# A change to a kernel

A Trainium2 kernel in raw Bass. Each change is traced through the code before it is run; then its result is given, and at the end why.

## The inputs

From the reference program:

~~~python
kernel_name = 'mk_prb_d1_jaxref_r8_7f3f34'
~~~

The reference program's inputs, by name, type and shape:

~~~text
L0_attn_X: float32 [8, 512, 128]
L0_attn_W_q: float32 [128, 128]
L0_attn_W_k: float32 [32, 128]
L0_attn_W_v: float32 [32, 128]
L0_attn_W_o: float32 [128, 128]
L0_ffn_centroids: float32 [8, 128]
L0_ffn_gamma: float32 [8, 128]
L0_ffn_beta: float32 [8, 128]
L0_ffn_W1: float32 [8, 512, 128]
L0_ffn_b1: float32 [8, 512]
L0_ffn_W2: float32 [8, 128, 512]
L0_ffn_b2: float32 [8, 128]
~~~

## The kernel

This version passes the check below. Parts that the changes do not touch are left out, as marked.

~~~python
from contextlib import ExitStack
import numpy as np
import concourse.bass as bass
from concourse import mybir
F32 = mybir.dt.float32
BF16 = mybir.dt.bfloat16
I32 = mybir.dt.int32
ALU = mybir.AluOpType
ACT = mybir.ActivationFunctionType
AX = mybir.AxisListType.X
P = 128
NB = 8
NI = 4
NK = NB * NI
S = 512
D = 128
NH = 16
NG = 4
E = 8
F = 512
EPS = 1e-5
SCALE = 1.0 / float(np.sqrt(np.float32(8)))
NT = (NK * P + E * (P - 1)) // P
ROW = 1168
C_W1, C_W2, C_G, C_B, C_B1, C_B2 = 0, 512, 1024, 1025, 1026, 1040
K_ID, K_TRI, K_ONE, K_COS, K_SIN, K_MASK = 0, 128, 256, 512, 768, 1177
K_IE, K_IE8, K_J, K_T, K_P, K_Z, K_TOK = 1024, 1032, 1040, 1072, 1112, 1113, 1145
KW = 1177 + 512
XW = D + 2
NY = NK * P + NT * P
SPLIT = [(a, c) for a in range(3) for c in range(3)]
MROW = 96
class Flow:
    ENGINES = ("sync", "gpsimd", "scalar", "tensor", "vector")
    def __init__(self, nc, ctx):
        self.nc, self.ctx = nc, ctx
        self.queue = {e: [] for e in self.ENGINES}
        self.count, self.sems = {}, {}
        self.waited = {e: {} for e in self.ENGINES}
    def mark(self, sem, step):
        if sem not in self.sems:
            self.sems[sem] = self.ctx.enter_context(self.nc.semaphore(sem))
            self.count[sem] = 0
        self.count[sem] += step
        return sem, self.count[sem]
    def wait(self, eng, after):
        for m in after:
            if m is not None and self.waited[eng].get(m[0], 0) < m[1]:
                self.waited[eng][m[0]] = m[1]
                self.queue[eng].append(lambda e, s=self.sems[m[0]], v=m[1]: e.wait_ge(s, v))
    def do(self, eng, fn, after=(), sem=None, step=1):
        self.wait(eng, after)
        if sem is None:
            self.queue[eng].append(fn)
            return None
        m = self.mark(sem, step)
        self.queue[eng].append(lambda e, s=self.sems[sem]: fn(e).then_inc(s, step))
        return m
    def dma(self, eng, fn, after=(), sem=None):
        return self.do(eng, fn, after, sem, 16)
    def run(self, block):
        for name in self.ENGINES:
            def body(e, q=self.queue[name]):
                for f in q:
                    f(e)
            (block.sync if name == "sync" else block.gpsimd if name == "gpsimd" else block.scalar if name == "scalar"
             else block.tensor if name == "tensor" else block.vector)(body)
def build(nc, X_d, wq_d, wkv_d, wo_d, cen_d, tab_d, cst_d, out_d):
    with ExitStack() as ctx:
        fl = Flow(nc, ctx)
        do, dma = fl.do, fl.dma
        def sb(name, shape, dt=F32):
            return ctx.enter_context(nc.sbuf_tensor(name, shape, dt))
        def ps(name, shape, dt=F32):
            return ctx.enter_context(nc.psum_tensor(name, shape, dt))
        def dram(name, shape, dt=F32):
            return nc.dram_tensor(name, shape, dt, kind="Internal").ap()
        xs_d = dram("xs_d", (NT * P, XW))
        ys_d = dram("ys_d", (NY, D))
        qd = [dram(f"qd{b}", (P, 3, S), BF16) for b in range(NB)]
        kd = [dram(f"kd{b}", (32, 3, S), BF16) for b in range(NB)]
        cst = sb("cst", [P, KW])
        idf = cst[:, K_ID:K_ID + P]
        idb = sb("idb", [P, P], BF16)
        trib = sb("trib", [P, P], BF16)
        oneb = sb("oneb", [P, P], BF16)
        cosT = cst[:, K_COS:K_COS + 256].rearrange("p (i c) -> p i c", i=NI)
        sinT = cst[:, K_SIN:K_SIN + 256].rearrange("p (i c) -> p i c", i=NI)
        wq = sb("wq", [P, P])
        wkv = sb("wkv", [P, 64])
        wo = sb("wo", [P, P])
        cen = sb("cen", [P, E])
        X = sb("X", [P, NK, D])
        xh = sb("xh", [P, NK, XW])
        xr = sb("xr", [P, NK, D])
        rt = sb("rt", [P, NI, 64])
        xnT = sb("xnT", [P, S])
        xrT = sb("xrT", [P, S])
        qp = sb("qp", [P, 1, 3, S], BF16)
        kp = sb("kp", [32, 1, 3, S], BF16)
        qr = sb("qr", [P, S])
        kr = sb("kr", [32, S])
        Qop = sb("Qop", [P, 2, NH, S], BF16)
        Kop = sb("Kop", [P, 2, NG, S], BF16)
        V = sb("V", [P, NK, NG, 32])
        PT = [sb(f"PT{i}", [P, 4 * 1280]) for i in range(2)]
        st1, st2 = sb("st1", [P, NK, 6]), sb("st2", [P, NK, 6])
        mv1, mv2 = sb("mv1", [P, NK, 2]), sb("mv2", [P, NK, 2])
        rs1, rs2 = sb("rs1", [P, NK]), sb("rs2", [P, NK])
        mx = sb("mx", [P, 2, NI, 4])
        nm = sb("nm", [P, 2, NI, 2, 4], BF16)
        mT = sb("mT", [8, 2, S], BF16)
        O = sb("O", [P, 2, S])
        rden = sb("rden", [P, 2, NI, 4])
        att = sb("att", [P, 2, NI, D])
        attT = sb("attT", [P, S])
        xrf = xr[:, :, :].rearrange("p k d -> p (k d)")
        wt = [sb(f"wt{i}", [P, ROW])[:, :] for i in range(2)] + [xrf[:, 0:ROW]]
        xt = [sb(f"xt{i}", [P, XW])[:, :] for i in range(2)] + [xrf[:, ROW:ROW + XW]]
        tid = sb("tid", [P, 3], I32)
        hT = sb("hT", [P, 2, P])
# ... lines 122 to 134 left out
        MX = [ps(f"MX{i}", [P, 512]) for i in range(2)]
        SC = [ps(f"SC{i}", [P, 512]) for i in range(2)]
        PV = ps("PV", [P, 512])
        MI = [ps(f"MI{i}", [P, 512]) for i in range(3)]
        banks = {"next": 0, "free": [[], [], []], "held": [False] * 3}
        pending = []
        clock = [0]
        def later(slots, fn):
            if clock[0] == 0:
                fn()
            else:
                pending.append((clock[0] + slots, len(pending), fn))
        def tick():
            clock[0] += 1
            while any(p[0] <= clock[0] for p in pending):
                first_pending()
        def first_pending():
            p = min(pending, key=lambda x: x[0])
            pending.remove(p)
            p[2]()
        def misc():
            k = banks["next"] % 3
            banks["next"] += 1
            while banks["held"][k]:
                first_pending()
            banks["held"][k] = True
            return k
        def release(k, mark):
            banks["held"][k] = False
            banks["free"][k] = [mark]
        mi_free = banks["free"]
        x_in = []
        for b in range(NB):
            x_in.append(dma("sync", lambda e, b=b: e.dma_start(
                X[:, NI * b:NI * b + NI, :], X_d[b].rearrange("(i p) d -> p i d", p=P)), sem=f"l_x{b}"))
            if b == 0:
                l_c = dma("sync", lambda e: e.dma_start(cst[:, :], cst_d), sem="l_cst")
                for t, s in ((cen, cen_d), (wq, wq_d), (wkv, wkv_d), (wo, wo_d)):
                    l_w = dma("sync", lambda e, t=t, s=s: e.dma_start(t[:, :], s), sem="l_w")
        consts = None
        for t, k in ((idb, K_ID), (trib, K_TRI), (oneb, K_ONE)):
            consts = do("scalar", lambda e, t=t, k=k: e.activation(t[:, :], cst[:, k:k + P], ACT.Copy),
                        [l_c], "consts")
        z_v0 = do("gpsimd", lambda e: e.memset(V[:, 0:NI, :, :], 1.0), sem="clr")
        z_k, z_q = [], []
        for u in range(2):
            z = do("gpsimd", lambda e, u=u: e.memset(Kop[:, u, :, :].bitcast(F32), 0.0), sem="clr")
            z_k.append(do("gpsimd", lambda e, u=u: e.memset(Kop[MROW:MROW + 2, u, :, :], 1.0), [z], "clr"))
            z_q.append(do("gpsimd", lambda e, u=u: e.memset(Qop[:, u, :, :].bitcast(F32), 0.0), [z_k[u]], "clr"))
        z_v = do("gpsimd", lambda e: e.memset(V[:, NI:NK, :, :], 1.0), sem="clr")
        blank = PT[1][:, 0:NT * XW].rearrange("p (t d) -> p t d", t=NT)
        z = do("gpsimd", lambda e: e.memset(blank, 0.0), sem="clr")
        z = do("gpsimd", lambda e: e.tensor_scalar(
            blank[:, :, D], cst[:, K_T:K_T + NT], float(P), cst[:, K_P:K_P + 1], ALU.mult, ALU.add), [z, l_c], "clr")
        z = do("gpsimd", lambda e: e.tensor_scalar(blank[:, :, D], blank[:, :, D], float(NK * P), None, ALU.add),
               [z], "clr")
        zero_x = dma("sync", lambda e: e.dma_start(xs_d.rearrange("(t p) d -> p t d", p=P), blank), [z], "zx")
        do("gpsimd", lambda e: e.memset(xh[:, :, D + 1], 0.0), sem="clr")
        z_tok = do("gpsimd", lambda e: e.tensor_copy(xh[:, :, D], cst[:, K_TOK:K_TOK + NK]), sem="clr")
        st = {}
        def stats(which, b0, b1):
            dst, mv = (st1, mv1) if which == 1 else (st2, mv2)
            ks = range(NI * b0, NI * b1)
            for k in ks:
                src = X[:, k, :] if which == 1 else xh[:, k, 0:D]
                a = do("vector", lambda e, k=k, src=src: e.bn_stats(dst[:, k, :], src),
                       [x_in[k // NI] if which == 1 else st["n", k // NI]], "v_ln")
            for k in ks:
                a2 = do("vector", lambda e, k=k: e.bn_aggr(mv[:, k, :], dst[:, k, :]), [a], "v_ln")
            if which == 1:
                invert(1, b0, b1, a2)
            st["mv", which] = a2
        def invert(which, b0, b1, after):
            mv, rs = (mv1, rs1) if which == 1 else (mv2, rs2)
            r = rs[:, NI * b0:NI * b1]
            a = do("vector", lambda e: e.tensor_scalar(r, mv[:, NI * b0:NI * b1, 1], EPS, None, ALU.add), [after],
                   "v_ln")
            a = do("scalar", lambda e: e.activation(r, r, ACT.Sqrt), [a], "a_ln")
            a = do("vector", lambda e: e.reciprocal(r, r), [a], "v_ln")
            for b in range(b0, b1):
                st["rs", which, b] = a
        def stats2(b):
            stats(2, b, b + 1)
        def rstd2():
            invert(2, 0, NB, st["mv", 2])
        def norm(b):
            for k in range(NI * b, NI * b + NI):
                st["n", b] = do("vector", lambda e, k=k: e.tensor_scalar(
                    xh[:, k, 0:D], X[:, k, :], mv1[:, k, 0:1], rs1[:, k:k + 1], ALU.subtract, ALU.mult),
                    [st["rs", 1, b]], "v_ln")
        def residual(b):
            k0 = NI * b
            st["xs", b] = do("gpsimd", lambda e: e.tensor_tensor(
                X[:, k0:k0 + NI, :], X[:, k0:k0 + NI, :], xh[:, k0:k0 + NI, 0:D], ALU.add), [st["n", b]], "g_xs")
        def renorm(b):
            for k in range(NI * b, NI * b + NI):
                st["h", b] = do("vector", lambda e, k=k: e.tensor_scalar(
                    xh[:, k, 0:D], xh[:, k, 0:D], mv2[:, k, 0:1], rs2[:, k:k + 1], ALU.subtract, ALU.mult),
                    [st["rs", 2, b], st["r", b], st["xs", b], st["xnTp", b]], "v_xh")
        def router_in(b):
            k0, m = NI * b, misc()
            for i in range(NI):
                t = do("tensor", lambda e, i=i: e.transpose(MI[m][:, i * P:i * P + P], xh[:, k0 + i, 0:D], idf),
                       [l_c, st["n", b]] + mi_free[m], "p_xnT")
            st["xnTp", b] = t
            def read():
                st["xnTc"] = do("scalar", lambda e: e.activation(xnT[:, :], MI[m][:, :], ACT.Copy),
                                [t, st.get("xnT")], "a_xnT")
                release(m, st["xnTc"])
            later(1, read)
        def router(b):
# ... lines 246 to 250 left out
            st["xnT"] = t
            def read():
                st["sc"] = do("vector", lambda e: e.tensor_copy(
                    sc[:, k0:k0 + NI, :], MI[m][:, 0:NI * E].rearrange("p (i c) -> p i c", i=NI)), [t], "v_sc")
                release(m, st["sc"])
# ... lines 256 to 269 left out
        def project_in(b):
            m = misc()
            for i in range(NI):
                t = do("tensor", lambda e, i=i: e.transpose(MI[m][:, i * P:i * P + P], xr[:, NI * b + i, :], idf),
                       [l_c, st["r", b]] + mi_free[m], "p_xrT")
            st["xrTp", b] = t
            def read():
                st["xrTc"] = do("scalar", lambda e: e.activation(xrT[:, :], MI[m][:, :], ACT.Copy),
                                [t, st.get("xrT")], "a_xrT")
                release(m, st["xrTc"])
            later(1, read)
        def project_v(b):
            k0, m = NI * b, misc()
            for i in range(NI):
                t = do("tensor", lambda e, i=i: e.matmul(MI[m][:, i * 32:i * 32 + 32], xrT[:, i * P:i * P + P],
                                                         wkv[:, 32:64], start=True, stop=True),
                       [st["xrTc"], l_w] + mi_free[m], "p_q")
            st["xrT"] = t
            def read():
                st["V", b] = do("vector", lambda e: e.tensor_copy(
                    V[:, k0:k0 + NI, :, 0:8], MI[m][:, 0:P].rearrange("p (i g d) -> p i g d", i=NI, g=NG)),
                    [t, z_v0 if b == 0 else z_v], "v_v")
                release(m, st["V", b])
            later(1, read)
        def project(b, key):
            u, m = 0, misc()
            w, part, rem, n, dst = (wq[:, :], qp, qr, P, qd[b]) if key == "q" else (wkv[:, 0:32], kp, kr, 32, kd[b])
            src = MI[m]
            t = do("tensor", lambda e: e.matmul(src[0:n, :], w, xrT[:, :], start=True, stop=True),
                   [st["xrTc"], l_w] + mi_free[m], "p_q")
            st["xrT"] = t
            def part0():
                a = do("scalar", lambda e: e.activation(part[0:n, u, 0, :], src[0:n, :], ACT.Copy),
                       [t, st.get((key, u))], "a_sp")
                later(1, lambda: rest1(a))
            def rest1(a):
                v = do("vector", lambda e: e.tensor_tensor(rem[0:n, :], src[0:n, :], part[0:n, u, 0, :], ALU.subtract),
                       [a, st.get((key, "r"))], "v_sp")
                release(m, v)
                later(1, lambda: part1(v))
            def part1(v):
                a = do("scalar", lambda e: e.activation(part[0:n, u, 1, :], rem[0:n, :], ACT.Copy), [v], "a_sp")
                later(1, lambda: part2(a))
            def part2(a):
                v = do("vector", lambda e: e.tensor_tensor(part[0:n, u, 2, :], rem[0:n, :], part[0:n, u, 1, :],
                                                           ALU.subtract), [a], "v_sp")
                st[key, "r"] = v
                st[key, u] = dma("sync", lambda e: e.dma_start(dst, part[0:n, u, :, :]), [v], f"st_{key}{u}")
            later(1, part0)
        def operands(b):
            u = b % 2
            free = [z_k[u], z_q[u]] + [st.get(("scored", b - 2, g)) for g in range(NG)]
            for r, (a, c) in enumerate(SPLIT):
                dma("sync", lambda e, r=r, a=a: e.dma_start(
                    Qop[8 * r:8 * r + 8, u, :, :], qd[b][:, a, :].rearrange("(h d) t -> d h t", d=8)),
                    [st["q", 0]] + free, f"ld_op{u}")
                st["op", b] = dma("sync", lambda e, r=r, c=c: e.dma_start(
                    Kop[8 * r:8 * r + 8, u, :, :], kd[b][:, c, :].rearrange("(g d) t -> d g t", d=8)),
                    [st["k", 0]], f"ld_op{u}")
        def route():
            seq = lambda fn, after=(), eng="vector": do(eng, fn, list(after), "v_rt")
            bc = lambda a: a.unsqueeze(2).to_broadcast([P, NK, E])
            kc = lambda o, n: cst[:, o:o + n]
            a = seq(lambda e: e.tensor_reduce(smx[:, :], sc[:, :, :], AX, ALU.max), [st["sc"], l_c])
            x = do("scalar", lambda e: e.activation(ea[:, :], smx[:, :], ACT.Exp, scale=-1.0), [a], "a_al")
            a = seq(lambda e: e.tensor_tensor(eq[:, :, :], sc[:, :, :], bc(smx[:, :]), ALU.is_equal), [a])
            a = seq(lambda e: e.scalar_tensor_tensor(
# ... lines 337 to 377 left out
        def weights(t):
            st["wt", t] = dma("gpsimd", lambda e: e.indirect_dma_start(
                out=wt[t % 3], out_offset=None, in_=tab_d,
                in_offset=bass.IndirectOffsetOnAxis(ap=widx[:, t:t + 1], axis=0)),
                [st["widx"], st.get(("y", t - 3)), st["xrTp", 2]], f"ld_wt{t % 3}")
        def scatter(k):
            st["scat"] = dma("gpsimd", lambda e: e.indirect_dma_start(
                out=xs_d, out_offset=bass.IndirectOffsetOnAxis(ap=posi[:, k:k + 1], axis=0),
                in_=xh[:, k, :], in_offset=None),
                [st["pos"], zero_x, z_tok, st["h", k // NI]], "scat")
        def load_tile(t):
            st["xt", t] = dma("sync", lambda e: e.dma_start(xt[t % 3], xs_d[t * P:t * P + P, :]),
                              [st["scat"], st.get(("xT", t - 3)), st.get(("tid", t - 3)), st["xrTp", 2]], f"ld_xt{t % 3}")
        def ffn_in(t):
# ... lines 392 to 395 left out
            w = wt[t % 3]
            def read():
                st["hT", t] = do("vector", lambda e: e.tensor_scalar(
                    hT[:, t % 2, :], MI[m][:, 0:P], w[:, C_G:C_G + 1], w[:, C_B:C_B + 1], ALU.mult, ALU.add),
                    [p, st["wt", t], st.get(("h", t - 2, "mm"))], "v_hT")
                release(m, st["hT", t])
                st["tid", t] = do("vector", lambda e: e.tensor_copy(
                    tid[:, t % 3:t % 3 + 1], xt[t % 3][:, D:D + 1]), [st.get(("yst", t - 3))], "v_tid")
            later(1, read)
        def ffn_up(t):
# ... lines 406 to 410 left out
            st["h", t, "mm"] = p
            def read():
                for c in range(4):
                    a = do("scalar", lambda e, c=c: e.activation(
                        h1[:, t % 2, c, :], MI[m][:, c * P:c * P + P], ACT.Relu, bias=w[:, C_B1 + c:C_B1 + c + 1]),
                        [p, st.get(("ymm", t - 2))], "a_h")
                release(m, a)
                st["hh", t] = a
            later(1, read)
        def ffn_down(t):
# ... lines 421 to 425 left out
            st["ymm", t] = p
            def read():
                st["y", t] = do("vector", lambda e: e.tensor_tensor(
                    yt[:, t % 2, :], MI[m][:, 0:D], w[:, C_B2:C_B2 + D], ALU.add),
                    [p, st.get(("yst", t - 2))], "v_y")
                release(m, st["y", t])
            later(1, read)
        def ffn_out(t):
            st["yst", t] = dma("gpsimd", lambda e: e.indirect_dma_start(
                out=ys_d, out_offset=bass.IndirectOffsetOnAxis(ap=tid[:, t % 3:t % 3 + 1], axis=0),
                in_=yt[:, t % 2, :], in_offset=None), [st["y", t], st["tid", t]], f"st_y{t % 2}")
            if t + 3 < NT:
                weights(t + 3)
                load_tile(t + 3)
        mxn, scn = [0], [0]
        mx_free, sc_free = [None, None], [None, None]
        def max_units(n):
            b, g = n // NG, n % NG
            u, q = b % 2, n % 2
            def unit(i, hs):
                def emit():
                    k = mxn[0] % 2
                    mxn[0] += 1
                    w = (i + 1) * P
                    for j, h in enumerate(hs):
                        t = do("tensor", lambda e, j=j, h=h: e.matmul(
                            MX[k][:, j * w:j * w + w], Qop[0:MROW, u, 4 * g + h, i * P:i * P + P],
                            Kop[0:MROW, u, g, 0:w], start=True, stop=True), [st["op", b], mx_free[k]], "p_mx")
                    for j, h in enumerate(hs):
                        a = do("vector", lambda e, j=j, h=h: e.tensor_tensor_reduce(
                            MX[k][:, j * w:j * w + w], MX[k][:, j * w:j * w + w], cst[:, K_MASK + S - w:K_MASK + S], 1.0, -3e38,
                            ALU.add, ALU.max, mx[:, q, i, h:h + 1]), [t, st.get(("nm", n - 2))], "v_mx")
                    mx_free[k] = st["mx", n] = a
                return emit
            return ([unit(3, [h]) for h in range(4)] + [unit(2, [h]) for h in range(4)]
                    + [unit(1, [0, 1]), unit(1, [2, 3]), unit(0, [0, 1, 2, 3])])
        def max_split(n):
            q = n % 2
            a = do("vector", lambda e: e.tensor_scalar(nm[:, q, :, 0, :], mx[:, q, :, :], -1.0, None, ALU.mult),
                   [st["mx", n], st.get(("mTp", n - 2))], "v_nm")
            st["nm", n] = do("vector", lambda e: e.scalar_tensor_tensor(
                out=nm[:, q, :, 1, :], in0=mx[:, q, :, :], scalar=-1.0, in1=nm[:, q, :, 0, :], op0=ALU.mult,
                op1=ALU.subtract), [a], "v_nm")
        def max_rows(n):
            b, g = n // NG, n % NG
            u, q, m = b % 2, n % 2, misc()
            pt = MI[m][:, :].bitcast(BF16)
            for i in range(NI):
                t = do("tensor", lambda e, i=i: e.transpose(
                    pt[0:8, i * P:i * P + P], nm[:, q, i, :, :].rearrange("p a h -> p (a h)"), idb[:, :]),
                    [st["nm", n]] + mi_free[m], "p_mT")
            st["mTp", n] = t
            def read():
                a = do("scalar", lambda e: e.activation(mT[:, q, :], pt[0:8, 0:S], ACT.Copy),
                       [t, st.get(("m", n - 2))], "a_mT")
                release(m, a)
                for r in range(2):
                    st["m", n] = dma("sync", lambda e, r=r: e.dma_start(
                        Qop[MROW + r:MROW + r + 1, u, 4 * g:4 * g + 4, :], mT[4 * r:4 * r + 4, q, :]),
                        [a, st.get(("scored", b - 2, g)), z_q[u]], f"ld_m{q}")
            later(1, read)
        OFF = [0, 2048, 2048 + 1536, 2048 + 1536 + 1024]
        def score_units(n):
            b, g = n // NG, n % NG
            u, q = b % 2, n % 2
            def unit(j, hs, last):
                def emit():
                    k = scn[0] % 2
                    scn[0] += 1
                    w = S - j * P
                    o = OFF[j] + hs[0] * w
                    t = do("tensor", lambda e: e.matmul(
                        SC[k][:, 0:w * len(hs)].rearrange("p (h s) -> p h s", s=w),
                        Kop[:, u, g, j * P:j * P + P], Qop[:, u, 4 * g + hs[0]:4 * g + hs[0] + len(hs), j * P:S],
                        start=True, stop=True), [st["m", n], st["op", b], sc_free[k]], "p_sc2")
                    st["scored", b, g] = t
                    sc_free[k] = do("scalar", lambda e: e.activation(
                        PT[q][:, o:o + w * len(hs)], SC[k][:, 0:w * len(hs)], ACT.Exp, scale=SCALE),
                        [t, st.get(("pv", n - 2))], "a_ex")
                    if last:
                        blk = PT[q][:, OFF[j]:OFF[j] + 4 * w].rearrange("p (h s) -> p h s", s=w)[:, :, 0:P]
                        st["P", n, j] = do("gpsimd", lambda e: e.affine_select(
                            out=blk, in_=blk, compare_op=ALU.is_ge, fill=0.0, base=0,
                            pattern=[[0, 4], [1, P]], channel_multiplier=-1), [sc_free[k]], "g_mask")
                return emit
            return ([unit(0, [h], h == 3) for h in range(4)] + [unit(1, [h], h == 3) for h in range(4)]
                    + [unit(2, [0, 1], False), unit(2, [2, 3], True), unit(3, [0, 1, 2, 3], True)])
        def pv_units(n):
            b, g = n // NG, n % NG
            q = n % 2
            def unit(j):
                def emit():
                    w = S - j * P
                    for h in range(4):
                        t = do("tensor", lambda e, h=h: e.matmul(
                            PV[32 * h:32 * h + 32, j * P:S], V[:, NI * b + j, g, :],
                            PT[q][:, OFF[j] + h * w:OFF[j] + h * w + w], start=(j == 0), stop=(j == 3),
                            skip_group_check=True),
                            [st["P", n, j], st["V", b], st.get(("O", n - 1))], "p_pv")
                    st["pv", n] = t
                    if j == 3:
                        def read():
                            st["O", n] = do("scalar", lambda e: e.activation(O[:, q, :], PV[:, :], ACT.Copy),
                                            [t, st.get(("Ot", n - 2))], "a_O")
                        later(1, read)
                return emit
            return [unit(j) for j in range(4)]
        def heads(n):
            b, g = n // NG, n % NG
            q, m = n % 2, misc()
            for i in range(NI):
                t = do("tensor", lambda e, i=i: e.transpose(MI[m][:, i * P:i * P + P], O[:, q, i * P:i * P + P], idf),
                       [st["O", n]] + mi_free[m], "p_Ot")
            st["Ot", n] = t
            v = MI[m][:, :].rearrange("p (i h c) -> p i h c", i=NI, h=4)
            def read():
                r = do("vector", lambda e: e.reciprocal(rden[:, q, :, :], v[:, :, :, 8]), [t], "v_rd")
                st["att", b] = do("vector", lambda e: e.tensor_tensor(
                    att[:, b % 2, :, 32 * g:32 * g + 32].rearrange("p i (h d) -> p i h d", h=4), v[:, :, :, 0:8],
                    rden[:, q, :, :].unsqueeze(3).to_broadcast([P, NI, 4, 8]), ALU.mult),
                    [r, st.get(("aT", b - 2))], "v_att")
                release(m, st["att", b])
            later(1, read)
        def mix(b):
            u, m = b % 2, misc()
            for i in range(NI):
                t = do("tensor", lambda e, i=i: e.transpose(MI[m][:, i * P:i * P + P], att[:, u, i, :], idf),
                       [st["att", b]] + mi_free[m], "p_aT")
            st["aT", b] = t
            def read():
                c = do("scalar", lambda e: e.activation(attT[:, :], MI[m][:, :], ACT.Copy), [t, st.get("wo")], "a_aT")
                release(m, c)
                later(1, lambda: product(c))
            def product(c):
                m2 = misc()
                for i in range(NI):
                    t2 = do("tensor", lambda e, i=i: e.matmul(MI[m2][:, i * P:i * P + P], attT[:, i * P:i * P + P],
                                                              wo[:, :], start=True, stop=True),
                            [c, l_w] + mi_free[m2], "p_wo")
                st["wo"] = t2
                later(1, lambda: add(m2, t2))
            def add(m2, t2):
                xv = X[:, NI * b:NI * b + NI, :].rearrange("p i d -> p (i d)")
                st["acc", b] = do("vector", lambda e: e.tensor_tensor(xv, MI[m2][:, :], xv, ALU.add),
                                  [t2, st["xs", b]], "v_acc")
                release(m2, st["acc", b])
            later(1, read)
        def load_y(b):
            st["yg", b] = dma("sync", lambda e: e.dma_start(
                xh[:, NI * b:NI * b + NI, 0:D], ys_d[b * S:b * S + S, :].rearrange("(i p) d -> p i d", p=P)),
                [st["yst", NT - 1], st["yst", NT - 2], st["scat"]], f"ld_yg{b}")
        def finish(b):
            for i in range(NI):
                k = NI * b + i
                a = do("vector", lambda e, k=k, i=i: e.scalar_tensor_tensor(
                    out=X[:, k, :], in0=xh[:, k, 0:D], scalar=alpha[:, k:k + 1], in1=X[:, k, :], op0=ALU.mult,
                    op1=ALU.add), [st["yg", b], st["alpha"], st["acc", b]], "v_fin")
            st["fin", b] = a
            st["out"] = dma("sync", lambda e: e.dma_start(
                out_d[b].rearrange("(i p) d -> p i d", p=P), X[:, NI * b:NI * b + NI, :]), [a], "st_out")
        NS = NB * NG
# ... lines 587 to 592 left out
        project(0, "q")
        project_v(0)
        operands(0)
        stats(1, 1, NB)
        for b in range(1, NB):
            norm(b)
            if b < 3:
                rope(b, "gpsimd")
                residual(b)
        router_in(0)
# ... lines 603 to 605 left out
        def first():
            for t in range(3):
                weights(t)
                load_tile(t)
# ... lines 610 to 619 left out
        def at(r, s, fn, *a):
            side.setdefault((r, s), []).append(lambda: fn(*a))
# ... lines 622 to 644 left out
        FIRST, LAST = 7, NS + 2
        per = len(todo) / (11 * (LAST - FIRST))
        owed = 0.0
        for r in range(NS + 5):
# ... lines 649 to 651 left out
            for s in range(11):
# ... lines 653 to 657 left out
                if s < len(mxu):
                    mxu[s]()
                if s % 3 == 0 and pvu:
                    pvu[s // 3]()
                if s == 2 and 0 <= r - 4 < NS:
                    heads(r - 4)
                if s == 5 and 0 <= r - 4 < NS and (r - 4) % NG == NG - 1:
                    mix((r - 4) // NG)
                for f in side.get((r, s), []):
                    f()
                if r >= FIRST:
                    owed += per
                    while owed >= 1 and todo:
                        todo.pop(0)()
                        owed -= 1
# ... lines 673 to 681 left out
        while todo or pending:
            tick()
            if todo:
                todo.pop(0)()
                if not todo:
                    for b in range(NB):
                        load_y(b)
        for b in range(NB):
            if ("fin", b) not in st:
                finish(b)
        fl.wait("sync", [st["out"], st["yst", NT - 1], st["yst", NT - 2], st["scat"], zero_x,
                         st["q", 0], st["k", 0]])
        fl.run(ctx.enter_context(nc.Block()))
def kernel(**inputs):
    import concourse.bacc as bacc
    from concourse.bass_utils import run_bass_kernel_spmd
    a = {k[3:]: np.asarray(v) for k, v in inputs.items()}
    f32 = np.float32
    tab = np.zeros((E, P, ROW), f32)
    tab[:, :, C_W1:C_W1 + F] = a["ffn_W1"].transpose(0, 2, 1)
    tab[:, :, C_W2:C_W2 + F] = a["ffn_W2"].transpose(0, 2, 1).reshape(E, 4, P, D).transpose(0, 2, 1, 3).reshape(E, P, F)
    tab[:, :, C_G] = a["ffn_gamma"]
    tab[:, :, C_B] = a["ffn_beta"]
    tab[:, :, C_B1:C_B1 + 4] = a["ffn_b1"].reshape(E, 4, P).transpose(0, 2, 1)
    tab[:, :, C_B2:C_B2 + D] = a["ffn_b2"][:, None, :]
    cst = np.zeros((P, KW), f32)
    p = np.arange(P)
    cst[:, K_ID:K_ID + P] = np.eye(P)
    cst[:, K_MASK + S - P:K_MASK + S] = np.where(p[None, :] > p[:, None], -1e30, 0.0)
    cst[:, K_TRI:K_TRI + P] = p[:, None] < p[None, :]
    cst[:, K_ONE:K_ONE + P] = 1.0
    theta = (f32(1.0) / f32(10000.0) ** (np.arange(64, dtype=f32) / f32(64))).astype(f32)
    ang = np.arange(S, dtype=f32)[:, None] * theta[None, :]
    for k, fn in ((K_COS, np.cos), (K_SIN, np.sin)):
        cst[:, k:k + 256] = fn(ang).astype(f32).reshape(NI, P, 64).transpose(1, 0, 2).reshape(P, 256)
    cst[:, K_IE:K_IE + E] = np.arange(E)
    cst[:, K_IE8:K_IE8 + E] = np.arange(E) + 8
    cst[:, K_J:K_J + 32] = np.arange(32) * P
    cst[:, K_T:K_T + NT] = np.arange(NT)
    cst[:, K_P] = p
    cst[:, K_TOK:K_TOK + NK] = np.arange(NK)[None, :] * P + p[:, None]
    arrays = {
        "X": a["attn_X"],
        "wq": a["attn_W_q"].T,
        "wkv": np.concatenate([a["attn_W_k"], a["attn_W_v"]]).T,
        "wo": a["attn_W_o"].T,
        "cen": a["ffn_centroids"].T,
        "tab": tab.reshape(E * P, ROW),
        "cst": cst,
    }
    arrays = {"in_" + k: np.ascontiguousarray(v) for k, v in arrays.items()}
    nc = bacc.Bacc("TRN2", target_bir_lowering=False, num_devices=1)
    args = [nc.dram_tensor(k, v.shape, mybir.dt.from_np(v.dtype), kind="ExternalInput").ap() for k, v in arrays.items()]
    out = nc.dram_tensor("out", (NB, S, D), F32, kind="ExternalOutput").ap()
    build(nc, *args, out)
    r = run_bass_kernel_spmd(nc, [arrays], core_ids=[0])
    return r.results[0]["out"]
~~~

## The check

Each version is built for the chip and then run in the instruction-level simulator with its race detector on. The run must end, and the outputs must be finite and agree with the reference within bounds. A version can fail by a data race, a semaphore race, a deadlock, NaN or inf, wrong values, a read of memory that it has not written, or a refusal by the build. The simulator fills memory that was never written with NaN and refuses most reads of bytes that still belong to an earlier tile.

## Change 1, to the kernel above

~~~diff
--- before.py
+++ after.py
@@ -65,7 +65,7 @@
                     f(e)
             (block.sync if name == "sync" else block.gpsimd if name == "gpsimd" else block.scalar if name == "scalar"
              else block.tensor if name == "tensor" else block.vector)(body)
-def build(nc, X_d, wq_d, wkv_d, wo_d, cen_d, tab_d, cst_d, out_d):
+def build(nc, X_d, wq_d, wkv_d, wo_d, cen_d, tab_d, cst_d, pad_d, blank_d, out_d):
     with ExitStack() as ctx:
         fl = Flow(nc, ctx)
         do, dma = fl.do, fl.dma
@@ -77,6 +77,7 @@
             return nc.dram_tensor(name, shape, dt, kind="Internal").ap()
         xs_d = dram("xs_d", (NT * P, XW))
         ys_d = dram("ys_d", (NY, D))
+        od = [dram(f"od{b}", (NG, P, S)) for b in range(NB)]
         qd = [dram(f"qd{b}", (P, 3, S), BF16) for b in range(NB)]
         kd = [dram(f"kd{b}", (32, 3, S), BF16) for b in range(NB)]
         cst = sb("cst", [P, KW])
@@ -96,24 +97,23 @@
         rt = sb("rt", [P, NI, 64])
         xnT = sb("xnT", [P, S])
         xrT = sb("xrT", [P, S])
-        qp = sb("qp", [P, 1, 3, S], BF16)
-        kp = sb("kp", [32, 1, 3, S], BF16)
+        qp = sb("qp", [P, 3, S], BF16)
+        kp = sb("kp", [P, 3, P], BF16)
         qr = sb("qr", [P, S])
-        kr = sb("kr", [32, S])
+        kr = sb("kr", [P, P])
         Qop = sb("Qop", [P, 2, NH, S], BF16)
         Kop = sb("Kop", [P, 2, NG, S], BF16)
         V = sb("V", [P, NK, NG, 32])
         PT = [sb(f"PT{i}", [P, 4 * 1280]) for i in range(2)]
         st1, st2 = sb("st1", [P, NK, 6]), sb("st2", [P, NK, 6])
         mv1, mv2 = sb("mv1", [P, NK, 2]), sb("mv2", [P, NK, 2])
-        rs1, rs2 = sb("rs1", [P, NK]), sb("rs2", [P, NK])
-        mx = sb("mx", [P, 2, NI, 4])
-        nm = sb("nm", [P, 2, NI, 2, 4], BF16)
-        mT = sb("mT", [8, 2, S], BF16)
+        rs1, rs2, nb2 = (sb(n, [P, NK]) for n in ("rs1", "rs2", "nb2"))
+        mx = sb("mx", [P, 2, 4, NI])
+        nm = sb("nm", [P, 2, 2, 4, NI], BF16)
+        mT = sb("mT", [32, 2, P], BF16)
         O = sb("O", [P, 2, S])
-        rden = sb("rden", [P, 2, NI, 4])
-        att = sb("att", [P, 2, NI, D])
-        attT = sb("attT", [P, S])
+        den = sb("den", [P, 2, S])
+        attT = sb("attT", [P, 2, S])
         xrf = xr[:, :, :].rearrange("p k d -> p (k d)")
         wt = [sb(f"wt{i}", [P, ROW])[:, :] for i in range(2)] + [xrf[:, 0:ROW]]
         xt = [sb(f"xt{i}", [P, XW])[:, :] for i in range(2)] + [xrf[:, ROW:ROW + XW]]
@@ -163,34 +163,28 @@
             banks["held"][k] = False
             banks["free"][k] = [mark]
         mi_free = banks["free"]
-        x_in = []
-        for b in range(NB):
-            x_in.append(dma("sync", lambda e, b=b: e.dma_start(
-                X[:, NI * b:NI * b + NI, :], X_d[b].rearrange("(i p) d -> p i d", p=P)), sem=f"l_x{b}"))
-            if b == 0:
-                l_c = dma("sync", lambda e: e.dma_start(cst[:, :], cst_d), sem="l_cst")
-                for t, s in ((cen, cen_d), (wq, wq_d), (wkv, wkv_d), (wo, wo_d)):
-                    l_w = dma("sync", lambda e, t=t, s=s: e.dma_start(t[:, :], s), sem="l_w")
+        def load_x(b):
+            return dma("sync", lambda e: e.dma_start(
+                X[:, NI * b:NI * b + NI, :], X_d[b].rearrange("(i p) d -> p i d", p=P)), sem=f"l_x{b}")
+        def load_pad(u):
+            dma("sync", lambda e: e.dma_start(
+                Kop[72:P, u, :, :].bitcast(F32).rearrange("p g s -> p (g s)"), pad_d[:, 0:1024]), sem=f"pad{u}")
+            return dma("sync", lambda e: e.dma_start(
+                Qop[72:P, u, :, :].bitcast(F32).rearrange("p h s -> p (h s)"), pad_d[:, 1024:5120]), sem=f"pad{u}")
+        x_in = [load_x(0)]
+        l_c = dma("sync", lambda e: e.dma_start(cst[:, :], cst_d), sem="l_cst")
+        for t, s in ((wkv, wkv_d), (wq, wq_d), (cen, cen_d), (wo, wo_d)):
+            l_w = dma("sync", lambda e, t=t, s=s: e.dma_start(t[:, :], s), sem="l_w")
+        x_in += [load_x(1), load_x(2)]
+        pads = [load_pad(0)]
+        x_in += [load_x(b) for b in range(3, NB)]
         consts = None
         for t, k in ((idb, K_ID), (trib, K_TRI), (oneb, K_ONE)):
             consts = do("scalar", lambda e, t=t, k=k: e.activation(t[:, :], cst[:, k:k + P], ACT.Copy),
                         [l_c], "consts")
-        z_v0 = do("gpsimd", lambda e: e.memset(V[:, 0:NI, :, :], 1.0), sem="clr")
-        z_k, z_q = [], []
-        for u in range(2):
-            z = do("gpsimd", lambda e, u=u: e.memset(Kop[:, u, :, :].bitcast(F32), 0.0), sem="clr")
-            z_k.append(do("gpsimd", lambda e, u=u: e.memset(Kop[MROW:MROW + 2, u, :, :], 1.0), [z], "clr"))
-            z_q.append(do("gpsimd", lambda e, u=u: e.memset(Qop[:, u, :, :].bitcast(F32), 0.0), [z_k[u]], "clr"))
-        z_v = do("gpsimd", lambda e: e.memset(V[:, NI:NK, :, :], 1.0), sem="clr")
-        blank = PT[1][:, 0:NT * XW].rearrange("p (t d) -> p t d", t=NT)
-        z = do("gpsimd", lambda e: e.memset(blank, 0.0), sem="clr")
-        z = do("gpsimd", lambda e: e.tensor_scalar(
-            blank[:, :, D], cst[:, K_T:K_T + NT], float(P), cst[:, K_P:K_P + 1], ALU.mult, ALU.add), [z, l_c], "clr")
-        z = do("gpsimd", lambda e: e.tensor_scalar(blank[:, :, D], blank[:, :, D], float(NK * P), None, ALU.add),
-               [z], "clr")
-        zero_x = dma("sync", lambda e: e.dma_start(xs_d.rearrange("(t p) d -> p t d", p=P), blank), [z], "zx")
+        z_v = do("gpsimd", lambda e: e.memset(V[:, :, :, :], 1.0), sem="clr")
         do("gpsimd", lambda e: e.memset(xh[:, :, D + 1], 0.0), sem="clr")
-        z_tok = do("gpsimd", lambda e: e.tensor_copy(xh[:, :, D], cst[:, K_TOK:K_TOK + NK]), sem="clr")
+        z_tok = do("gpsimd", lambda e: e.tensor_copy(xh[:, :, D], cst[:, K_TOK:K_TOK + NK]), [l_c], sem="clr")
         st = {}
         def stats(which, b0, b1):
             dst, mv = (st1, mv1) if which == 1 else (st2, mv2)
@@ -211,6 +205,10 @@
                    "v_ln")
             a = do("scalar", lambda e: e.activation(r, r, ACT.Sqrt), [a], "a_ln")
             a = do("vector", lambda e: e.reciprocal(r, r), [a], "v_ln")
+            if which == 2:
+                a = do("vector", lambda e: e.scalar_tensor_tensor(
+                    out=nb2[:, NI * b0:NI * b1], in0=mv[:, NI * b0:NI * b1, 0], scalar=-1.0, in1=r, op0=ALU.mult,
+                    op1=ALU.mult), [a], "v_ln")
             for b in range(b0, b1):
                 st["rs", which, b] = a
         def stats2(b):
@@ -228,9 +226,9 @@
                 X[:, k0:k0 + NI, :], X[:, k0:k0 + NI, :], xh[:, k0:k0 + NI, 0:D], ALU.add), [st["n", b]], "g_xs")
         def renorm(b):
             for k in range(NI * b, NI * b + NI):
-                st["h", b] = do("vector", lambda e, k=k: e.tensor_scalar(
-                    xh[:, k, 0:D], xh[:, k, 0:D], mv2[:, k, 0:1], rs2[:, k:k + 1], ALU.subtract, ALU.mult),
-                    [st["rs", 2, b], st["r", b], st["xs", b], st["xnTp", b]], "v_xh")
+                st["h", b] = do("scalar", lambda e, k=k: e.activation(
+                    xh[:, k, 0:D], xh[:, k, 0:D], ACT.Identity, bias=nb2[:, k:k + 1], scale=rs2[:, k:k + 1]),
+                    [st["rs", 2, b], st["r", b], st["xs", b], st["xnTp", b]], "a_xh")
         def router_in(b):
             k0, m = NI * b, misc()
             for i in range(NI):
@@ -288,44 +286,54 @@
             def read():
                 st["V", b] = do("vector", lambda e: e.tensor_copy(
                     V[:, k0:k0 + NI, :, 0:8], MI[m][:, 0:P].rearrange("p (i g d) -> p i g d", i=NI, g=NG)),
-                    [t, z_v0 if b == 0 else z_v], "v_v")
+                    [t, z_v], "v_v")
                 release(m, st["V", b])
             later(1, read)
         def project(b, key):
-            u, m = 0, misc()
-            w, part, rem, n, dst = (wq[:, :], qp, qr, P, qd[b]) if key == "q" else (wkv[:, 0:32], kp, kr, 32, kd[b])
-            src = MI[m]
-            t = do("tensor", lambda e: e.matmul(src[0:n, :], w, xrT[:, :], start=True, stop=True),
-                   [st["xrTc"], l_w] + mi_free[m], "p_q")
+            m = misc()
+            part, rem, n = (qp, qr, S) if key == "q" else (kp, kr, P)
+            src = MI[m][:, 0:n]
+            if key == "q":
+                t = do("tensor", lambda e: e.matmul(src, wq[:, :], xrT[:, :], start=True, stop=True),
+                       [st["xrTc"], l_w] + mi_free[m], "p_q")
+            else:
+                for c in range(NI):
+                    t = do("tensor", lambda e, c=c: e.matmul(
+                        MI[m][32 * c:32 * c + 32, 0:P], wkv[:, 0:32], xrT[:, c * P:c * P + P], start=True, stop=True),
+                        [st["xrTc"], l_w] + mi_free[m], "p_q")
             st["xrT"] = t
             def part0():
-                a = do("scalar", lambda e: e.activation(part[0:n, u, 0, :], src[0:n, :], ACT.Copy),
-                       [t, st.get((key, u))], "a_sp")
+                a = do("scalar", lambda e: e.activation(part[:, 0, :], src, ACT.Copy), [t, st.get(key)], "a_sp")
                 later(1, lambda: rest1(a))
             def rest1(a):
-                v = do("vector", lambda e: e.tensor_tensor(rem[0:n, :], src[0:n, :], part[0:n, u, 0, :], ALU.subtract),
+                v = do("vector", lambda e: e.tensor_tensor(rem[:, :], src, part[:, 0, :], ALU.subtract),
                        [a, st.get((key, "r"))], "v_sp")
                 release(m, v)
                 later(1, lambda: part1(v))
             def part1(v):
-                a = do("scalar", lambda e: e.activation(part[0:n, u, 1, :], rem[0:n, :], ACT.Copy), [v], "a_sp")
+                a = do("scalar", lambda e: e.activation(part[:, 1, :], rem[:, :], ACT.Copy), [v], "a_sp")
                 later(1, lambda: part2(a))
             def part2(a):
-                v = do("vector", lambda e: e.tensor_tensor(part[0:n, u, 2, :], rem[0:n, :], part[0:n, u, 1, :],
-                                                           ALU.subtract), [a], "v_sp")
+                v = do("vector", lambda e: e.tensor_tensor(part[:, 2, :], rem[:, :], part[:, 1, :], ALU.subtract),
+                       [a], "v_sp")
                 st[key, "r"] = v
-                st[key, u] = dma("sync", lambda e: e.dma_start(dst, part[0:n, u, :, :]), [v], f"st_{key}{u}")
+                if key == "q":
+                    st[key] = dma("sync", lambda e: e.dma_start(qd[b], qp[:, :, :]), [v], "st_q")
+                else:
+                    for c in range(NI):
+                        st[key] = dma("sync", lambda e, c=c: e.dma_start(
+                            kd[b][:, :, c * P:c * P + P], kp[32 * c:32 * c + 32, :, :]), [v], "st_k")
             later(1, part0)
         def operands(b):
             u = b % 2
-            free = [z_k[u], z_q[u]] + [st.get(("scored", b - 2, g)) for g in range(NG)]
+            free = [pads[u]] + [st.get(("scored", b - 2, g)) for g in range(NG)]
             for r, (a, c) in enumerate(SPLIT):
                 dma("sync", lambda e, r=r, a=a: e.dma_start(
                     Qop[8 * r:8 * r + 8, u, :, :], qd[b][:, a, :].rearrange("(h d) t -> d h t", d=8)),
-                    [st["q", 0]] + free, f"ld_op{u}")
+                    [st["q"]] + free, f"ld_op{u}")
                 st["op", b] = dma("sync", lambda e, r=r, c=c: e.dma_start(
                     Kop[8 * r:8 * r + 8, u, :, :], kd[b][:, c, :].rearrange("(g d) t -> d g t", d=8)),
-                    [st["k", 0]], f"ld_op{u}")
+                    [st["k"]] + free, f"ld_op{u}")
         def route():
             seq = lambda fn, after=(), eng="vector": do(eng, fn, list(after), "v_rt")
             bc = lambda a: a.unsqueeze(2).to_broadcast([P, NK, E])
@@ -454,35 +462,34 @@
                     for j, h in enumerate(hs):
                         a = do("vector", lambda e, j=j, h=h: e.tensor_tensor_reduce(
                             MX[k][:, j * w:j * w + w], MX[k][:, j * w:j * w + w], cst[:, K_MASK + S - w:K_MASK + S], 1.0, -3e38,
-                            ALU.add, ALU.max, mx[:, q, i, h:h + 1]), [t, st.get(("nm", n - 2))], "v_mx")
+                            ALU.add, ALU.max, mx[:, q, h, i:i + 1]), [t, st.get(("nm", n - 2))], "v_mx")
                     mx_free[k] = st["mx", n] = a
                 return emit
             return ([unit(3, [h]) for h in range(4)] + [unit(2, [h]) for h in range(4)]
                     + [unit(1, [0, 1]), unit(1, [2, 3]), unit(0, [0, 1, 2, 3])])
         def max_split(n):
             q = n % 2
-            a = do("vector", lambda e: e.tensor_scalar(nm[:, q, :, 0, :], mx[:, q, :, :], -1.0, None, ALU.mult),
+            a = do("vector", lambda e: e.tensor_scalar(nm[:, q, 0, :, :], mx[:, q, :, :], -1.0, None, ALU.mult),
                    [st["mx", n], st.get(("mTp", n - 2))], "v_nm")
             st["nm", n] = do("vector", lambda e: e.scalar_tensor_tensor(
-                out=nm[:, q, :, 1, :], in0=mx[:, q, :, :], scalar=-1.0, in1=nm[:, q, :, 0, :], op0=ALU.mult,
+                out=nm[:, q, 1, :, :], in0=mx[:, q, :, :], scalar=-1.0, in1=nm[:, q, 0, :, :], op0=ALU.mult,
                 op1=ALU.subtract), [a], "v_nm")
         def max_rows(n):
             b, g = n // NG, n % NG
             u, q, m = b % 2, n % 2, misc()
             pt = MI[m][:, :].bitcast(BF16)
-            for i in range(NI):
-                t = do("tensor", lambda e, i=i: e.transpose(
-                    pt[0:8, i * P:i * P + P], nm[:, q, i, :, :].rearrange("p a h -> p (a h)"), idb[:, :]),
-                    [st["nm", n]] + mi_free[m], "p_mT")
-            st["mTp", n] = t
+            t = st["mTp", n] = do("tensor", lambda e: e.transpose(
+                pt[0:32, 0:P], nm[:, q, :, :, :].rearrange("p a h i -> p (a h i)"), idb[:, :]),
+                [st["nm", n], consts] + mi_free[m], "p_mT")
             def read():
-                a = do("scalar", lambda e: e.activation(mT[:, q, :], pt[0:8, 0:S], ACT.Copy),
+                a = do("scalar", lambda e: e.activation(mT[:, q, :], pt[0:32, 0:P], ACT.Copy),
                        [t, st.get(("m", n - 2))], "a_mT")
                 release(m, a)
                 for r in range(2):
                     st["m", n] = dma("sync", lambda e, r=r: e.dma_start(
-                        Qop[MROW + r:MROW + r + 1, u, 4 * g:4 * g + 4, :], mT[4 * r:4 * r + 4, q, :]),
-                        [a, st.get(("scored", b - 2, g)), z_q[u]], f"ld_m{q}")
+                        Qop[MROW + r:MROW + r + 1, u, 4 * g:4 * g + 4, :].rearrange("p h (i s) -> p (h i) s", s=P),
+                        mT[16 * r:16 * r + 16, q, :]),
+                        [a, st.get(("scored", b - 2, g)), pads[u]], f"ld_m{q}")
             later(1, read)
         OFF = [0, 2048, 2048 + 1536, 2048 + 1536 + 1024]
         def score_units(n):
@@ -532,44 +539,34 @@
             return [unit(j) for j in range(4)]
         def heads(n):
             b, g = n // NG, n % NG
-            q, m = n % 2, misc()
-            for i in range(NI):
-                t = do("tensor", lambda e, i=i: e.transpose(MI[m][:, i * P:i * P + P], O[:, q, i * P:i * P + P], idf),
-                       [st["O", n]] + mi_free[m], "p_Ot")
-            st["Ot", n] = t
-            v = MI[m][:, :].rearrange("p (i h c) -> p i h c", i=NI, h=4)
-            def read():
-                r = do("vector", lambda e: e.reciprocal(rden[:, q, :, :], v[:, :, :, 8]), [t], "v_rd")
-                st["att", b] = do("vector", lambda e: e.tensor_tensor(
-                    att[:, b % 2, :, 32 * g:32 * g + 32].rearrange("p i (h d) -> p i h d", h=4), v[:, :, :, 0:8],
-                    rden[:, q, :, :].unsqueeze(3).to_broadcast([P, NI, 4, 8]), ALU.mult),
-                    [r, st.get(("aT", b - 2))], "v_att")
-                release(m, st["att", b])
-            later(1, read)
+            st["Ot", n] = dma("sync", lambda e: e.dma_start(od[b][g], O[:, n % 2, :]), [st["O", n]], f"st_o{n % 2}")
+            if g == NG - 1:
+                u = b % 2
+                for g2 in range(NG):
+                    for c, dst in ((0, attT), (8, den)):
+                        src = od[b][g2].rearrange("(h c) s -> h c s", c=32)[:, c:c + 8, :]
+                        st["att", b] = dma("sync", lambda e, src=src, dst=dst, g2=g2: e.dma_start(
+                            dst[32 * g2:32 * g2 + 32, u, :], src),
+                            [st["Ot", n], st["Ot", n - 1], st.get(("wo", b - 2))], f"ld_att{u}")
         def mix(b):
-            u, m = b % 2, misc()
-            for i in range(NI):
-                t = do("tensor", lambda e, i=i: e.transpose(MI[m][:, i * P:i * P + P], att[:, u, i, :], idf),
-                       [st["att", b]] + mi_free[m], "p_aT")
-            st["aT", b] = t
-            def read():
-                c = do("scalar", lambda e: e.activation(attT[:, :], MI[m][:, :], ACT.Copy), [t, st.get("wo")], "a_aT")
-                release(m, c)
-                later(1, lambda: product(c))
-            def product(c):
-                m2 = misc()
+            u = b % 2
+            r = do("vector", lambda e: e.reciprocal(den[:, u, :], den[:, u, :]), [st["att", b]], "v_att")
+            c = do("vector", lambda e: e.tensor_tensor(attT[:, u, :], attT[:, u, :], den[:, u, :], ALU.mult), [r],
+                   "v_att")
+            def product():
+                m = misc()
                 for i in range(NI):
-                    t2 = do("tensor", lambda e, i=i: e.matmul(MI[m2][:, i * P:i * P + P], attT[:, i * P:i * P + P],
-                                                              wo[:, :], start=True, stop=True),
-                            [c, l_w] + mi_free[m2], "p_wo")
-                st["wo"] = t2
-                later(1, lambda: add(m2, t2))
-            def add(m2, t2):
+                    t = do("tensor", lambda e, i=i: e.matmul(MI[m][:, i * P:i * P + P], attT[:, u, i * P:i * P + P],
+                                                             wo[:, :], start=True, stop=True),
+                           [c, l_w] + mi_free[m], "p_wo")
+                st["wo", b] = t
+                later(1, lambda: add(m, t))
+            def add(m, t):
                 xv = X[:, NI * b:NI * b + NI, :].rearrange("p i d -> p (i d)")
-                st["acc", b] = do("vector", lambda e: e.tensor_tensor(xv, MI[m2][:, :], xv, ALU.add),
-                                  [t2, st["xs", b]], "v_acc")
-                release(m2, st["acc", b])
-            later(1, read)
+                st["acc", b] = do("vector", lambda e: e.tensor_tensor(xv, MI[m][:, :], xv, ALU.add),
+                                  [t, st["xs", b]], "v_acc")
+                release(m, st["acc", b])
+            later(1, product)
         def load_y(b):
             st["yg", b] = dma("sync", lambda e: e.dma_start(
                 xh[:, NI * b:NI * b + NI, 0:D], ys_d[b * S:b * S + S, :].rearrange("(i p) d -> p i d", p=P)),
@@ -593,6 +590,8 @@
         project(0, "q")
         project_v(0)
         operands(0)
+        pads.append(load_pad(1))
+        zero_x = dma("sync", lambda e: e.dma_start(xs_d, blank_d), sem="zx")
         stats(1, 1, NB)
         for b in range(1, NB):
             norm(b)
@@ -661,7 +660,7 @@
                     pvu[s // 3]()
                 if s == 2 and 0 <= r - 4 < NS:
                     heads(r - 4)
-                if s == 5 and 0 <= r - 4 < NS and (r - 4) % NG == NG - 1:
+                if s == 9 and 0 <= r - 4 < NS and (r - 4) % NG == NG - 1:
                     mix((r - 4) // NG)
                 for f in side.get((r, s), []):
                     f()
@@ -690,7 +689,7 @@
             if ("fin", b) not in st:
                 finish(b)
         fl.wait("sync", [st["out"], st["yst", NT - 1], st["yst", NT - 2], st["scat"], zero_x,
-                         st["q", 0], st["k", 0]])
+                         st["q"], st["k"], pads[1]])
         fl.run(ctx.enter_context(nc.Block()))
 def kernel(**inputs):
     import concourse.bacc as bacc
@@ -720,6 +719,10 @@
     cst[:, K_T:K_T + NT] = np.arange(NT)
     cst[:, K_P] = p
     cst[:, K_TOK:K_TOK + NK] = np.arange(NK)[None, :] * P + p[:, None]
+    pad = np.zeros((P - 72, 5120), f32)
+    pad[MROW - 72:MROW - 70, 0:1024].view(np.uint32)[:] = 0x3F803F80
+    blank = np.zeros((NT * P, XW), f32)
+    blank[:, D] = NK * P + np.arange(NT * P)
     arrays = {
         "X": a["attn_X"],
         "wq": a["attn_W_q"].T,
@@ -728,6 +731,8 @@
         "cen": a["ffn_centroids"].T,
         "tab": tab.reshape(E * P, ROW),
         "cst": cst,
+        "pad": pad,
+        "blank": blank,
     }
     arrays = {"in_" + k: np.ascontiguousarray(v) for k, v in arrays.items()}
     nc = bacc.Bacc("TRN2", target_bir_lowering=False, num_devices=1)
~~~

### Trace

1. Hunks in diff order.
- `build` gains `pad_d, blank_d`; DRAM `od{b}` (4,128,512).
- SBUF: `qp`, `kp` [128,3,128], `kr` [128,128], `nb2`, `mx`/`nm` reordered, `mT` [32,2,128], `den`, `attT` [128,2,512]; `rden`, `att` removed.
- Loads: `load_x`, `load_pad` (sems `pad0/1`), `l_w` order; Kop/Qop memsets and the PT[1] blank removed; one V memset; `z_tok` waits `l_c`.
- `invert` writes `nb2`; `renorm` moves to scalar, sem `a_xh`.
- `project`: k goes to four 32-partition blocks, sems `st_q`, `st_k`; `operands` waits pads.
- `max_units`, `max_split`, `max_rows`: index order, one transpose.
- `heads`/`mix`: DRAM bounce, sems `st_o0/1`, `ld_att0/1`; mix moves to s==9.
- `pads[1]` and `zero_x` after `operands(0)`; the final wait; host arrays.

2. Space per partition: kp 3072 to 768, kr 2048 to 512, mT 2048 to 512, att -4096, rden -128, den +4096, attT +2048, nb2 +128. The net is -3328 bytes, so space closes.

3. Does every row of Kop/Qop have a writer before reading? Operands fill 9*8 = 72 rows, 0..71. The pad fills 72..127: Kop `[56,4,256]` f32 is 1024 words, Qop is 4096, and the sum is 5120 columns of `pad_d`. Host rows 24 and 25 of `pad` are 96 and 97, set to 0x3F803F80, which is bf16 1.0 twice. The rest is zero. This matches the removed memsets.

4. Order of the pads. `operands(b)` puts `pads[u]` into `free` on the sync queue before each load, so `st["op", b]` implies the pad landed. Pad waits are for 32, both DMAs of that semaphore; the Trainium skill's DMA page says only the full count means the data landed. `max_rows` writes rows 96 and 97 after `pads[u]`. `pads[1]` is appended before the round loop, where `operands(1)` and n=4 occur. Closed.

5. Removed gpsimd work. The `l_c` wait that stood in front of the blank computation now stands at `z_tok`, so later gpsimd reads of cst still come after it. `clr` is 1 for V, 2 for column D+1, 3 for `z_tok`; waiting for 3 covers all. `project_v` waits `z_v` for every b. PT[1] has no early user left. `zero_x` is bound before any scatter in the rounds, and scatter waits for it. NT = 5112//128 = 39; blank is (4992,130) with column D = 4096 + row, equal to the removed t*128+p+4096.

6. `l_w` is the last mark, 64, so the order of the four loads does not matter. Each `x_in` has its own semaphore. Closed.

7. renorm: rs*x + (-mean*rs) equals the old form up to rounding. `nb2` is computed after the reciprocal on `v_ln` and becomes `st["rs", 2, b]`, which renorm waits for. Both pointer operands are [128,1] SBUF. Readers of xh are covered by the waits on r, xs and xnTp; the stats read is covered through rs2. Scatter waits on `st["h"]`, now `a_xh`. ACT arithmetic is legal on SBUF.

8. project k: four matmuls of M=32 write partitions 0, 32, 64, 96, columns 0..127 of one bank. Each `start=True` clears only its own quadrant by the Trainium skill's PSUM page, and different column tiles may share the bank. part0 waits on the last matmul; matmuls complete in order. Later reads follow a, v, a, v, and `release(m, v)` comes after both PSUM reads.

9. k stores: `kp[32c:32c+32]` is [32,3,128] into `kd[b][:, :, 128c:...]`, same shape. `st["k"]` is 64 per block of tokens, cumulative. The next `part0` waits for it before overwriting kp; rem is guarded by `st[key,"r"]`. `operands` waits for the last store. Whether `operands(b)` is emitted after part2(b) depends on lines left out, but the slots of the chain are unchanged.

10. Max path: `mx[:, q, h, i]`, nm flattened a*16+h*4+i. The transpose gives pt[0:32,0:128] bf16, unit step and even length, which the PSUM page accepts. mT rows 16r..16r+15 are (h,i); the destination is 4 heads of 512 split into 16 runs of 128, in (h i) order with step 128. The old call paired [1,4,512] with [4,512]; the new one pairs [1,16,128] with [16,128], the same kind of leading 1. The mT rewrite waits for `("m", n-2)`. `consts` guards idb.

11. heads: n=0 stores O[:,0] into od0[0] after `st["O",0]`. O[:,0] is rewritten by n=2 after `("Ot", 0)`; heads(n) is emitted in round n+4, as before. For b=0, n=3: the loads wait for Ot 3 (`st_o1`=32) and Ot 2 (`st_o0`=32), covering all four stores. Can a later store fill these counts? Stores of n=4 sit behind these waits on sync. In-flight pairs on one semaphore: O of n+2 is written only after Ot n. For the last block, n=31: 256 on each. Closed.

12. att loads: source rows 32h+c for c in 0..7 give values; 8..15 are ones columns of V, thus denominators. Destination row 32g+8h+d equals the row order of wo. Source [4,8,512], destination [32,512]: 16384 elements each, in the same order, with dim 0 carrying partitions on the SBUF side. Would a shape check refuse this? The passing code only shows a differing rank with a size-1 dimension, so this regrouping is not established by it. The Trainium skill does not say. It remains a build risk with no printed line against it.

13. Reuse of attT/den: 8 DMAs, 128 on `ld_att{u}` per block. Block b+2 waits for `("wo", b)`, after the multiply and the reciprocal of b; it is emitted eight rounds later. mix waits the full count.

14. mix at s==9: product at s==10, add at s==0 of the next round. For b=7 that is round 35, then 36, within range(37), and `pending` drains anyhow. `heads` at s==2 of the same round sets `st["att", b]` before mix. finish for earlier blocks may be scheduled in lines left out; it needs `yg`, which follows the expert work. The product's matmuls take `mi_free[m]`, and add releases the bank.

15. Deadlock: every wait names a mark recorded earlier in emission, so each queue entry depends only on earlier entries, sync included. The final wait covers `pads[1]`, `st["q"]` and `st["k"]`.

16. Left out in part: ffn_down, ffn_in, ffn_up, rope, route, router; nothing printed changes their operands.

17. No fault was found. The riskiest access is the attT/den load from `od`, closed for ordering by `[st["Ot", n], st["Ot", n - 1], st.get(("wo", b - 2))]`. What remains is the regrouped DMA shape of step 12. The forecast is a pass.

Verdict before the run: it passes the check (chance of passing: 84 in 100).

### Result

The version passed the check.

## Why change 1 passed

A near version was refused by the build:

~~~text
AssertionError: Cannot rearrange SBTensorHandle or PSumTensorHandle across different partitions
  line 737, in kernel: build(nc, *args, out)
  line 658, in build: heads(r - 4)
  line 542, in heads: o = O[:, q, :].rearrange("(h c) s -> h c s", c=32)
~~~

From that version to this one:

~~~diff
--- before.py
+++ after.py
@@ -78,4 +78,5 @@
         xs_d = dram("xs_d", (NT * P, XW))
         ys_d = dram("ys_d", (NY, D))
+        od = [dram(f"od{b}", (NG, P, S)) for b in range(NB)]
         qd = [dram(f"qd{b}", (P, 3, S), BF16) for b in range(NB)]
         kd = [dram(f"kd{b}", (32, 3, S), BF16) for b in range(NB)]
@@ -539,10 +540,13 @@
         def heads(n):
             b, g = n // NG, n % NG
-            q, u = n % 2, b % 2
-            o = O[:, q, :].rearrange("(h c) s -> h c s", c=32)
-            for c, dst in ((0, attT), (8, den)):
-                st["Ot", n] = st["att", b] = dma("sync", lambda e, c=c, dst=dst: e.dma_start(
-                    dst[32 * g:32 * g + 32, u, :], o[:, c:c + 8, :]), [st["O", n], st.get(("wo", b - 2))],
-                    f"ld_att{u}")
+            st["Ot", n] = dma("sync", lambda e: e.dma_start(od[b][g], O[:, n % 2, :]), [st["O", n]], f"st_o{n % 2}")
+            if g == NG - 1:
+                u = b % 2
+                for g2 in range(NG):
+                    for c, dst in ((0, attT), (8, den)):
+                        src = od[b][g2].rearrange("(h c) s -> h c s", c=32)[:, c:c + 8, :]
+                        st["att", b] = dma("sync", lambda e, src=src, dst=dst, g2=g2: e.dma_start(
+                            dst[32 * g2:32 * g2 + 32, u, :], src),
+                            [st["Ot", n], st["Ot", n - 1], st.get(("wo", b - 2))], f"ld_att{u}")
         def mix(b):
             u = b % 2
~~~

The fragile place is the regrouping of the rows of `O`. From each head's 32 rows the loads take eight value rows and eight denominator rows, and here the partition axis is split as `(h c)` for that. The near version did this on the SBUF tensor itself: `o = O[:, q, :].rearrange("(h c) s -> h c s", c=32)`. The build refused it: "Cannot rearrange SBTensorHandle or PSumTensorHandle across different partitions". The rule that decides the case is in that message; its likely ground is on the Trainium skill's DMA page: a DMA takes the partition of its SBUF side from dim 0 only, while here the later dim `c` would step partitions.

This version stores `O[:, n % 2, :]` whole into `od[b][g]`, made by `dram(...)`, and splits there: `od[b][g2].rearrange("(h c) s -> h c s", c=32)[:, c:c + 8, :]`. The SBUF side, `dst[32 * g2:32 * g2 + 32, u, :]`, stays a plain slice.

The DRAM detour needs two orders that the code states. The loads name `[st["Ot", n], st["Ot", n - 1], st.get(("wo", b - 2))]`: for block 0 these are 32 on `st_o1` and 32 on `st_o0`, which cover all four stores. Both buffers of block b - 2 are free once its `wo` matmuls end. Source [4, 8, 512] and destination [32, 512] hold 16384 elements each, and row 32g+8h+d agrees on both sides.

The trace in hindsight. No step that bears on the verdict is false; in step 1 the shape [128,3,128] fits `kp` alone, since `qp` is `[P, 3, S]`. Steps 11 to 13 decided the forecast: recounted, 32 on each store semaphore for block 0, 256 on each at n=31, and eight loads of 16, or 128, per block. The open doubt was step 12, "It remains a build risk with no printed line against it"; the result settles that the builder accepts this regrouping and the simulator's values agree. The trace saw the DRAM bounce but did not say why it is there: step 12 notes that dim 0 carries the partitions on the SBUF side, but the trace never asked on which handle the `rearrange` that splits them falls, the point of the near refusal. Steps 4, 9 and 14 lean partly on emission order in left-out lines. Behaviour on the chip: not run.

To carry over. When a change regroups rows that lie on partitions, check which side carries the `rearrange` that splits the partition axis: the builder refused it on the SBUF tensor and took it on the DRAM copy, which then needs waits covering every store before the loads.
